# A change to a kernel

A Trainium2 kernel in Tile for eight cores. Each change is traced through the code before it is run; then its result is given, and at the end why.

## The inputs

From the reference program:

~~~python
kernel_name = 'mk_sandwich_d2_jaxref_r8_bdbc2e'
~~~

The reference program's inputs, by name, type and shape, before any split over the cores:

~~~text
L0_attn_hidden_states: bfloat16 [16, 256, 128]
L0_attn_Wq: bfloat16 [128, 128]
L0_attn_bq: bfloat16 [128]
L0_attn_Wk: bfloat16 [128, 128]
L0_attn_bk: bfloat16 [128]
L0_attn_Wv: bfloat16 [128, 128]
L0_attn_bv: bfloat16 [128]
L0_attn_Wo: bfloat16 [128, 128]
L0_attn_bo: bfloat16 [128]
L0_attn_ln_w: bfloat16 [128]
L0_attn_ln_b: bfloat16 [128]
L0_ffn_shared_w1: bfloat16 [512, 128]
L0_ffn_shared_w2: bfloat16 [128, 512]
L0_ffn_experts_w1: bfloat16 [8, 512, 128]
L0_ffn_experts_w2: bfloat16 [8, 128, 512]
L0_ffn_gate_w: bfloat16 [8, 128]
L1_attn_w_v: bfloat16 [128, 128]
L1_attn_b_v: bfloat16 [128]
L1_attn_w_wqk: bfloat16 [128, 256]
L1_attn_b_wqk: bfloat16 [256]
L1_attn_w_qk: bfloat16 [128, 256]
L1_attn_b_qk: bfloat16 [256]
L1_attn_w_out: bfloat16 [128, 128]
L1_attn_b_out: bfloat16 [128]
L1_attn_w_pos_embedding: bfloat16 [127]
L1_attn_pos_embedding: bfloat16 [511]
L1_ffn_Wr: bfloat16 [128, 16]
L1_ffn_Wg: bfloat16 [16, 128, 64]
L1_ffn_Wu: bfloat16 [16, 128, 64]
L1_ffn_Wd: bfloat16 [16, 64, 128]
L1_ffn_Sg: bfloat16 [128, 128]
L1_ffn_Su: bfloat16 [128, 128]
L1_ffn_Sd: bfloat16 [128, 128]
~~~

## The kernel

This version passes the check below. Lines that stand in the diff are not repeated here, as marked.

~~~python
# ... lines 1 to 7 stand in the diff
OP = mybir.AluOpType
AX = mybir.AxisListType
PSUM = bass.MemoryType.PSUM
EPS = 1e-5
NB = 2
S = 256
D = 128
NH = 16
# ... lines 16 to 123 stand in the diff
        self.rz = t([128, NB, 4, 32], F32, "rz")
        self.x1 = [t([128, 2, D], F32, f"xres{b}") for b in range(NB)]
# ... lines 126 to 135 stand in the diff
    def prep_w(self, e):
# ... lines 137 to 145 stand in the diff
        nc, wp = self.nc, self.wp
        st = wp.tile([128, n, 6], F32, name="bnst", tag=tag + "st")
        mv = wp.tile([128, n, 2], F32, name="bnmv", tag=tag + "mv")
        for i in range(n):
            nc.vector.bn_stats(st[:, i], y[:, i])
        for i in range(n):
            nc.vector.bn_aggr(mv[:, i], st[:, i])
        return mv
    def rstd(self, mv, tag):
        nc, wp = self.nc, self.wp
# ... lines 156 to 162 stand in the diff
        mv = self.stats(y, 2, "a")
        rs = self.rstd(mv, "a")
        t = wp.tile([128, 2, D], F32, name="lnt", tag="lnt")
        for i in range(2):
            nc.vector.tensor_scalar(t[:, i], y[:, i], mv[:, i, 0:1], rs[:, i:i + 1], OP.subtract, OP.mult)
        nc.vector.tensor_tensor(self.x1[b][:], t[:], x_in, OP.add)
    def ln(self, b):
        nc, wp = self.nc, self.wp
        mv = self.stats(self.x1[b], 2, "b")
        return mv, self.rstd(mv, "b")
# ... lines 173 to 197 stand in the diff
        nc.vector.reciprocal(rz, av[:, :, :, HD])
        nc.vector.tensor_tensor(out, av[:, :, :, 0:HD], rz.unsqueeze(3).broadcast_to([128, 2, NH, HD]), OP.mult)
    def transpose2(self, src, dst, tag):
# ... lines 201 to 207 stand in the diff
        T = 4
        x = self.x_bf[:].rearrange("p b i d -> p (b i) d")
        st = wp.tile([128, T, 6], F32, name="st0", bufs=1)
# ... lines 211 to 219 stand in the diff
        for b in range(NB):
            bs = slice(2 * b, 2 * b + 2)
            for i in (2 * b, 2 * b + 1):
                nc.vector.bn_stats(st[:, i], x[:, i])
                nc.vector.bn_aggr(mv[:, i], st[:, i])
            nc.scalar.activation(sd[:, 0, bs], mv[:, bs, 1], ACT.Sqrt, bias=bia[:, 0:1])
            nc.scalar.activation(sd[:, 1, bs], mv[:, bs, 1], ACT.Sqrt, bias=bia[:, 1:2], scale=1.0 + EPS)
            nc.vector.reciprocal(rs[:, :, bs], sd[:, :, bs])
            for i in (2 * b, 2 * b + 1):
# ... lines 229 to 235 stand in the diff
            qk = wp.tile([128, 2, 2 * D], BF, name="qk0")
            pss = []
# ... lines 238 to 244 stand in the diff
                nc.vector.reduce_sum(ss[:, i], sq[:].rearrange("p (h d) -> p h d", d=HD), axis=AX.X)
            nrm = wp.tile([128, 2, 32], F32, name="nrm0")
            nc.scalar.activation(nrm[:], ss[:], ACT.Sqrt)
            rn = wp.tile([128, 2, 32], F32, name="rn0")
            nc.vector.tensor_scalar(nrm[:], nrm[:], 1e-12, None, OP.max)
            nc.vector.reciprocal(rn[:], nrm[:])
            for i in range(2):
                nc.vector.tensor_tensor(qk[:, i].rearrange("p (h d) -> p h d", d=HD), pss[i][:, 0:2 * D].rearrange("p (h d) -> p h d", d=HD),
                                        rn[:, i].unsqueeze(2).broadcast_to([128, 32, HD]), OP.mult)
                nc.vector.tensor_copy(self.v1[0][b][:, i, :, 0:HD], pss[i][:, 2 * D:].rearrange("p (h d) -> p h d", d=HD))
# ... lines 255 to 269 stand in the diff
        av = self.attend(b, self.qT0[b], self.kz0[b], self.v1[0][b], 0)
        st = wp.tile([128, 2, NH, HD], BF, name="state", tag="state")
        self.normalise(av, self.rz[:, b, 0].rearrange("p (q h) -> p q h", q=2), st[:])
        sT = wp.tile([128, S], BF, name="stateT", tag="stateT")
        self.transpose2(st[:].rearrange("p q h d -> p q (h d)"), sT[:], "s")
        self.qT0[b] = sT
    def l0_step2(self, b):
        nc, wp = self.nc, self.wp
        av = self.attend(b, self.qT0[b], self.kz0[b], self.v1[0][b], 1)
        st = wp.tile([128, 2, NH, HD], BF, name="state2", tag="state")
        self.normalise(av, self.rz[:, b, 1].rearrange("p (q h) -> p q h", q=2), st[:])
        sT = wp.tile([128, S], BF, name="stateT2", tag="stateT")
        self.transpose2(st[:].rearrange("p q h d -> p q (h d)"), sT[:], "s")
        ops = self.pp.tile([128, 2, D], F32, name="ops", tag="ps")
        for i in range(2):
            nc.tensor.matmul(ops[:, i], sT[:, i * 128:(i + 1) * 128], self.wo[:], start=True, stop=True)
# ... lines 286 to 327 stand in the diff
        g2 = wp.tile([128, 2, 2], F32, name="g2", tag="g2")
        G = wp.tile([128, 2, 8], F32, name="G", tag="G")
        tmp = wp.tile([128, 2, 8], F32, name="Gt", tag="Gt")
        for i in range(2):
            nc.vector.max(m8[:, i], lg[:, i])
        nc.vector.tensor_tensor(dd[:], m8[:, :, 0], m8[:, :, 1], OP.subtract)
        th = wp.tile([128, 2], F32, name="th", tag="th")
        nc.scalar.activation(th[:], dd[:], ACT.Tanh, scale=0.5)
        nc.vector.tensor_scalar(g2[:, :, 0], th[:], 0.5, 0.5, OP.mult, OP.add)
        nc.vector.tensor_scalar(g2[:, :, 1], th[:], -0.5, 0.5, OP.mult, OP.add)
        for i in range(2):
# ... lines 339 to 351 stand in the diff
                    nc.tensor.matmul(yp[:, i], hs[:, c, i * 128:(i + 1) * 128], self.w2t[e][:, c], start=(c == 0), stop=(c == 3))
            if e == 8:
                nc.vector.tensor_copy(acc[:], yp[:])
# ... lines 355 to 386 stand in the diff
                for j in range(4):
                    for gg in range(2):
                        for hf in range(2):
                            r = slice(32 * (2 * gp + gg), 32 * (2 * gp + gg) + 32)
# ... lines 391 to 429 stand in the diff
        th = wp.tile([128, 2, 16], F32, name="th16", tag="th16")
        zs = wp.tile([128, 2], F32, name="zs", tag="zs")
        C = self.Cpad[b]
        for i in range(2):
            nc.vector.max(m8[:, i], lg[:, i])
        nc.vector.tensor_scalar(nm[:], m8[:, :, 0], -0.5, None, OP.mult)
        for i in range(2):
            nc.scalar.activation(th[:, i], lg[:, i], ACT.Tanh, bias=nm[:, i:i + 1], scale=0.5)
        nc.vector.tensor_scalar(th[:], th[:], -0.5, 0.5, OP.mult, OP.add)
        nc.vector.reciprocal(th[:], th[:])
        nc.vector.tensor_scalar(th[:], th[:], -1.0, None, OP.add)
        nc.vector.reduce_sum(zs[:], th[:], axis=AX.X)
        nc.vector.reciprocal(zs[:], zs[:])
        for i in range(2):
            nc.vector.tensor_scalar(lg[:, i], lg[:, i], m8[:, i, 1:2], zs[:, i:i + 1], OP.is_ge, OP.mult)
        nc.vector.tensor_tensor(C[:, :, 0:16], th[:], lg[:], OP.mult)
        CT = wp.tile([128, S], BF, name="CT", tag="CT")
        self.transpose2(C, CT[:], "c")
        Cb = wp.tile([128, 8, S], BF, name="Cb", tag="Cb")
        for q in range(4):
            ps = self.pp.tile([128, 2, S], F32, name="cbps", tag="ps")
# ... lines 451 to 464 stand in the diff
                nc.vector.tensor_tensor(h[:, c0:c1], gu[:, 1, 0:n], sg[:, 0:n], OP.mult)
            else:
                uc = wp.tile([128, 2, S], BF, name="uc", tag="uc", bufs=3)
                nc.vector.tensor_tensor(uc[:], gu[:, 1], Cb[:, c0:c1], OP.mult)
                nc.vector.tensor_tensor(h[:, c0:c1], uc[:], sg[:], OP.mult)
        for i in range(2):
            for c in range(9):
                nc.tensor.matmul(yp[:, i], h[:, c, i * 128:(i + 1) * 128], self.wd[:, c], start=(c == 0), stop=(c == 8))
        mv = self.stats(yp, 2, "a")
        rs = self.rstd(mv, "a")
        t = wp.tile([128, 2, D], F32, name="lnt2", tag="lnt")
        for i in range(2):
            nc.vector.tensor_scalar(t[:, i], yp[:, i], mv[:, i, 0:1], rs[:, i:i + 1], OP.subtract, OP.mult)
        nc.vector.tensor_tensor(mine, t[:], self.x1[b][:], OP.add)
def kernel(tc, ins, outs):
    nc = tc.nc
    out = outs[0]
    net = Net(tc, ins, outs)
# ... lines 483 to 508 stand in the diff
~~~

## The check

Each version is built for the chip and then run in the instruction-level simulator with its race detector on. The run must end, and the outputs must be finite and agree with the reference within bounds. A version can fail by a data race, a semaphore race, a deadlock, NaN or inf, wrong values, a read of memory that it has not written, or a refusal by the build. The simulator fills memory that was never written with NaN and refuses most reads of bytes that still belong to an earlier tile. Tile gives a tile its slot at its first write; tiles of one tag take their slots in the order in which the code first writes them, while other ready work may be reordered; a deadlock over slots is found when the kernel is built.

## Change 1, to the kernel above

~~~diff
--- before.py
+++ after.py
@@ -1,7 +1,7 @@
+import numpy as np
 import concourse.bass as bass
 import concourse.tile as tile
 from concourse import mybir
-from concourse.masks import make_identity
 F32 = mybir.dt.float32
 BF = mybir.dt.bfloat16
 ACT = mybir.ActivationFunctionType
@@ -16,108 +16,116 @@
 HD = 8
 def input_shard_spec():
     return {"L0_attn_hidden_states": (("core_a", "core_b", "hbm"), None, None)}
+def const_table():
+    p = np.arange(128)
+    bf = np.zeros((128, 384), np.float32)
+    bf[p, p] = 1.0
+    bf[0, 128:256] = 1.0
+    bf[p, 256 + 127 - p] = 1.0
+    words = (bf.view(np.uint32) >> 16).astype(np.uint16).view(np.float32)
+    rest = np.zeros((128, 8), np.float32)
+    rest[p, (p // HD) % 4] = 1.0
+    rest[:, 4:6] = -0.5
+    rest[:, 6] = EPS
+    rest[:, 7] = EPS * EPS
+    return np.concatenate([words, rest], axis=1)
 class Net:
     def __init__(self, tc, ins, outs):
         self.tc, self.nc, self.outs = tc, tc.nc, outs
+        self.xT, self.G, self.Cb, self.qk1 = [None] * NB, [None] * NB, [None] * NB, [None] * NB
         self.ins = {k: v[tuple(slice(None) for _ in v.shape)] for k, v in ins.items()}
     def load(self, cp):
         nc, ins = self.nc, self.ins
         t = lambda shape, dt, name: cp.tile(shape, dt, name=name)
+        sync, act, gp = nc.sync, nc.scalar, nc.gpsimd
         self.x_bf = t([128, NB, 2, D], BF, "x_bf")
         xin = ins["L0_attn_hidden_states"]
-        for b in range(NB):
-            nc.sync.dma_start(out=self.x_bf[:, b], in_=xin[b].rearrange("(i p) d -> p i d", p=128))
+        sync.dma_start(out=self.x_bf[:, 0], in_=xin[0].rearrange("(p i) d -> p i d", i=2))
         self.wqkv = t([128, 3, D], BF, "wqkv")
-        for i, n in enumerate(("Wq", "Wk", "Wv")):
-            nc.scalar.dma_start(out=self.wqkv[:, i], in_=ins["L0_attn_" + n][:, :])
+        self.cst = t([128, 200], F32, "cst")
+        act.dma_start(out=self.cst[:], in_=nc.inline_tensor(const_table(), name="const_table")[:, :])
+        self.lnwb = t([128, 2], BF, "lnwb")
         self.bqkv = t([128, 3 * D], BF, "bqkv")
         nc.vector.memset(self.bqkv[:], 0.0)
+        gp.dma_start(out=self.lnwb[:, 0:1], in_=ins["L0_attn_ln_w"].unsqueeze(1))
+        gp.dma_start(out=self.lnwb[:, 1:2], in_=ins["L0_attn_ln_b"].unsqueeze(1))
+        for i, n in enumerate(("Wq", "Wk", "Wv")):
+            (act, sync, act)[i].dma_start(out=self.wqkv[:, i], in_=ins["L0_attn_" + n][:, :])
+        sync.dma_start(out=self.x_bf[:, 1], in_=xin[1].rearrange("(p i) d -> p i d", i=2))
         for i, n in enumerate(("bq", "bk", "bv")):
-            nc.gpsimd.dma_start(out=self.bqkv[0:1, i * D:(i + 1) * D], in_=ins["L0_attn_" + n].unsqueeze(0))
-        self.lnwb = t([128, 2], BF, "lnwb")
-        for i, n in enumerate(("ln_w", "ln_b")):
-            nc.sync.dma_start(out=self.lnwb[:, i:i + 1], in_=ins["L0_attn_" + n].unsqueeze(1))
-        self.identf = t([128, 128], F32, "identf")
-        make_identity(nc, self.identf[:])
-        self.ident = t([128, 128], BF, "ident")
-        nc.vector.tensor_copy(self.ident[:], self.identf[:])
-        self.row0 = t([128, 128], BF, "row0")
-        nc.vector.memset(self.row0[:], 0.0)
-        nc.vector.memset(self.row0[0:1, :], 1.0)
-        self.maskf = t([128, 4], F32, "maskf")
-        nc.vector.reduce_sum(self.maskf[:], self.identf[:].rearrange("p (g j d) -> p j g d", g=4, j=4), axis=AX.XY)
+            sync.dma_start(out=self.bqkv[0:1, i * D:(i + 1) * D], in_=ins["L0_attn_" + n].unsqueeze(0))
+        cb = self.cst[:].bitcast(BF)
+        self.ident, self.row0, self.flip = cb[:, 0:128], cb[:, 128:256], cb[:, 256:384]
+        self.maskf = self.cst[:, 192:196]
+        self.nhalf = self.cst[:, 196:198]
+        self.epsc = self.cst[:, 198:200]
         self.selm = t([128, 4, S], BF, "selm")
-        nc.vector.tensor_copy(self.selm[:], self.maskf[:].unsqueeze(2).broadcast_to([128, 4, S]))
-        self.selc = t([128, 8, 128], BF, "selc")
-        nc.vector.tensor_copy(self.selc[:].rearrange("p c (a f) -> p (c a) f", a=2), self.identf[:, 0:16].unsqueeze(2).broadcast_to([128, 16, 64]))
-        self.Cpad = [t([128, 2, 128], BF, f"Cpad{b}") for b in range(NB)]
-        for b in range(NB):
-            nc.gpsimd.memset(self.Cpad[b][:], 0.0)
-        self.nhalf = t([128, 2], F32, "nhalf")
-        nc.vector.memset(self.nhalf[:], -0.5)
+        gp.tensor_copy(self.selm[:], self.maskf.unsqueeze(2).broadcast_to([128, 4, S]))
         self.v1 = []
         for layer in range(2):
             row = []
             for b in range(NB):
                 v = t([128, 2, NH, HD + 1], BF, f"v1_{layer}_{b}")
-                nc.gpsimd.memset(v[:], 1.0)
+                gp.memset(v[:], 1.0)
                 row.append(v)
             self.v1.append(row)
+        self.vlh = [t([128, 2, NH, 2, HD + 1], BF, f"vlh{b}") for b in range(NB)]
+        self.Cpad = [t([128, 2, 128], BF, f"Cpad{b}") for b in range(NB)]
         self.lnwbf = t([128, 2], F32, "lnwbf")
         nc.vector.tensor_copy(self.lnwbf[:], self.lnwb[:])
+        self.bo = t([128, D], BF, "bo")
+        sync.dma_start(out=self.bo[:], in_=ins["L0_attn_bo"].partition_broadcast(128))
         self.wo = t([128, D], BF, "wo")
-        nc.sync.dma_start(out=self.wo[:], in_=ins["L0_attn_Wo"][:, :])
-        self.bo = t([128, D], BF, "bo")
-        nc.gpsimd.dma_start(out=self.bo[:], in_=ins["L0_attn_bo"].partition_broadcast(128))
-        self.gw = t([128, D], BF, "gw")
-        nc.vector.memset(self.gw[:], 0.0)
-        nc.sync.dma_start(out=self.gw[0:8, :], in_=ins["L0_ffn_gate_w"][:, :])
+        sync.dma_start(out=self.wo[:], in_=ins["L0_attn_Wo"][:, :])
         self.w1n = t([128, 9, 4, D], BF, "w1n")
         self.w2n = t([128, 9, 512], BF, "w2n")
-        nc.sync.dma_start(out=self.w1n[:, 8], in_=ins["L0_ffn_shared_w1"].rearrange("(p c) d -> p c d", c=4))
-        nc.sync.dma_start(out=self.w2n[:, 8], in_=ins["L0_ffn_shared_w2"][:, :])
+        sync.dma_start(out=self.w1n[:, 8], in_=ins["L0_ffn_shared_w1"].rearrange("(p c) d -> p c d", c=4))
+        sync.dma_start(out=self.w2n[:, 8], in_=ins["L0_ffn_shared_w2"][:, :])
         for h in range(2):
             es = slice(4 * h, 4 * h + 4)
-            nc.sync.dma_start(out=self.w1n[:, es], in_=ins["L0_ffn_experts_w1"][es].rearrange("e (p c) d -> p e c d", c=4))
-            nc.sync.dma_start(out=self.w2n[:, es], in_=ins["L0_ffn_experts_w2"][es].rearrange("e d h -> d e h"))
+            sync.dma_start(out=self.w1n[:, es], in_=ins["L0_ffn_experts_w1"][es].rearrange("e (p c) d -> p e c d", c=4))
+            sync.dma_start(out=self.w2n[:, es], in_=ins["L0_ffn_experts_w2"][es].rearrange("e d h -> d e h"))
+        self.gw = t([128, D], BF, "gw")
+        gp.memset(self.gw[:], 0.0)
+        sync.dma_start(out=self.gw[0:8, :], in_=ins["L0_ffn_gate_w"][:, :])
+        for b in range(NB):
+            gp.memset(self.vlh[b][:], 0.0)
+            gp.memset(self.Cpad[b][:], 0.0)
+        self.selc = t([128, 8, 128], BF, "selc")
+        gp.tensor_copy(self.selc[:].rearrange("p c (a f) -> p (c a) f", a=2), self.ident[:, 0:16].unsqueeze(2).broadcast_to([128, 16, 64]))
         self.wv1 = t([128, D], BF, "wv1")
-        nc.sync.dma_start(out=self.wv1[:], in_=ins["L1_attn_w_v"][:, :])
+        sync.dma_start(out=self.wv1[:], in_=ins["L1_attn_w_v"][:, :])
         self.wwqk = t([128, 2 * D], BF, "wwqk")
-        nc.sync.dma_start(out=self.wwqk[:], in_=ins["L1_attn_w_wqk"][:, :])
+        sync.dma_start(out=self.wwqk[:], in_=ins["L1_attn_w_wqk"][:, :])
         self.wgqk = t([128, 2 * D], BF, "wgqk")
-        nc.sync.dma_start(out=self.wgqk[:], in_=ins["L1_attn_w_qk"][:, :])
+        sync.dma_start(out=self.wgqk[:], in_=ins["L1_attn_w_qk"][:, :])
         self.wout = t([128, D], BF, "wout")
-        nc.sync.dma_start(out=self.wout[:], in_=ins["L1_attn_w_out"][:, :])
+        sync.dma_start(out=self.wout[:], in_=ins["L1_attn_w_out"][:, :])
         self.b1v = t([128, D], BF, "b1v")
-        nc.gpsimd.dma_start(out=self.b1v[:], in_=ins["L1_attn_b_v"].partition_broadcast(128))
+        sync.dma_start(out=self.b1v[:], in_=ins["L1_attn_b_v"].partition_broadcast(128))
         self.b1o = t([128, D], BF, "b1o")
-        nc.gpsimd.dma_start(out=self.b1o[:], in_=ins["L1_attn_b_out"].partition_broadcast(128))
+        sync.dma_start(out=self.b1o[:], in_=ins["L1_attn_b_out"].partition_broadcast(128))
         bq4 = t([128, 8], BF, "bq4")
-        nc.gpsimd.dma_start(out=bq4[:, 0:2], in_=ins["L1_attn_b_wqk"].rearrange("(i p) -> p i", p=128))
-        nc.gpsimd.dma_start(out=bq4[:, 2:4], in_=ins["L1_attn_b_qk"].rearrange("(i p) -> p i", p=128))
-        nc.gpsimd.dma_start(out=bq4[:, 4:6], in_=ins["L1_attn_pos_embedding"][0:256].rearrange("(i p) -> p i", p=128))
+        sync.dma_start(out=bq4[:, 0:2], in_=ins["L1_attn_b_wqk"].rearrange("(i p) -> p i", p=128))
+        sync.dma_start(out=bq4[:, 2:4], in_=ins["L1_attn_b_qk"].rearrange("(i p) -> p i", p=128))
+        sync.dma_start(out=bq4[:, 4:6], in_=ins["L1_attn_pos_embedding"][0:256].rearrange("(i p) -> p i", p=128))
         for h in range(2):
-            nc.gpsimd.dma_start(out=bq4[h * 64:(h + 1) * 64, 6:7], in_=ins["L1_attn_w_pos_embedding"][0:64].unsqueeze(1))
+            sync.dma_start(out=bq4[h * 64:(h + 1) * 64, 6:7], in_=ins["L1_attn_w_pos_embedding"][0:64].unsqueeze(1))
         self.bq4r = bq4
         self.bq4 = t([128, 4], F32, "bq4f")
-        nc.vector.tensor_copy(self.bq4[:], bq4[:, 0:4])
-        self.flip = t([128, 128], BF, "flip")
-        nc.gpsimd.memset(self.flip[:], 0.0)
-        nc.gpsimd.affine_select(out=self.flip[:], in_=self.flip[:], compare_op=OP.not_equal, fill=1.0,
-                                base=-127, pattern=[[1, 128]], channel_multiplier=1)
         self.posb = t([128, 3], F32, "posb")
         self.wr = t([128, 16], BF, "wr")
-        nc.sync.dma_start(out=self.wr[:], in_=ins["L1_ffn_Wr"][:, :])
+        sync.dma_start(out=self.wr[:], in_=ins["L1_ffn_Wr"][:, :])
         self.wg = t([128, 18, 64], BF, "wg")
         self.wu = t([128, 18, 64], BF, "wu")
         self.wd = t([128, 9, D], BF, "wd")
         for w, n, s in ((self.wg, "Wg", "Sg"), (self.wu, "Wu", "Su")):
-            nc.sync.dma_start(out=w[:, 16:18].rearrange("p a f -> p (a f)"), in_=ins["L1_ffn_" + s][:, :])
-            nc.sync.dma_start(out=w[:, 0:16], in_=ins["L1_ffn_" + n].rearrange("e d f -> d e f"))
-        nc.sync.dma_start(out=self.wd[:, 8], in_=ins["L1_ffn_Sd"][:, :])
+            sync.dma_start(out=w[:, 16:18].rearrange("p a f -> p (a f)"), in_=ins["L1_ffn_" + s][:, :])
+            sync.dma_start(out=w[:, 0:16], in_=ins["L1_ffn_" + n].rearrange("e d f -> d e f"))
+        sync.dma_start(out=self.wd[:, 8], in_=ins["L1_ffn_Sd"][:, :])
         for h in range(2):
-            nc.sync.dma_start(out=self.wd[h * 64:(h + 1) * 64, 0:8],
-                              in_=ins["L1_ffn_Wd"].rearrange("(c two) f d -> two f c d", two=2)[h])
+            sync.dma_start(out=self.wd[h * 64:(h + 1) * 64, 0:8],
+                           in_=ins["L1_ffn_Wd"].rearrange("(c two) f d -> two f c d", two=2)[h])
         self.w1t = [t([128, 4, 128], BF, f"w1t{e}") for e in range(9)]
         self.w2t = [t([128, 4, 128], BF, f"w2t{e}") for e in range(9)]
         self.gwt = t([128, 8], BF, "gwt")
@@ -126,10 +134,11 @@
     def prep_small(self):
         nc = self.nc
         ps = self.pp.tile([128, 128], BF, name="prep_ps", tag="ps")
-        nc.tensor.transpose(ps[:], self.gw[:], self.ident[:])
+        nc.tensor.transpose(ps[:], self.gw[:], self.ident)
         nc.vector.tensor_copy(self.gwt[:], ps[:, 0:8])
         pf = self.pp.tile([128, 4], F32, name="flip_ps", tag="ps")
-        nc.tensor.matmul(pf[:, 0:3], self.flip[:], self.bq4r[:, 4:7], start=True, stop=True)
+        nc.tensor.matmul(pf[:, 0:3], self.flip, self.bq4r[:, 4:7], start=True, stop=True)
+        nc.vector.tensor_copy(self.bq4[:], self.bq4r[:, 0:4])
         nc.vector.tensor_copy(self.posb[:, 0:1], pf[:, 1:2])
         nc.vector.tensor_copy(self.posb[:, 1:2], pf[:, 0:1])
         nc.vector.tensor_copy(self.posb[:, 2:3], pf[:, 2:3])
@@ -137,9 +146,9 @@
         nc = self.nc
         ps = self.pp.tile([128, 2, 4, 128], BF, name="prepw_ps", tag="ps")
         for c in range(4):
-            nc.tensor.transpose(ps[:, 0, c], self.w1n[:, e, c], self.ident[:])
+            nc.tensor.transpose(ps[:, 0, c], self.w1n[:, e, c], self.ident)
         for c in range(4):
-            nc.tensor.transpose(ps[:, 1, c], self.w2n[:, e].rearrange("p (q c) -> p c q", c=4)[:, c], self.ident[:])
+            nc.tensor.transpose(ps[:, 1, c], self.w2n[:, e].rearrange("p (q c) -> p c q", c=4)[:, c], self.ident)
         nc.vector.tensor_copy(self.w1t[e][:], ps[:, 0])
         nc.vector.tensor_copy(self.w2t[e][:], ps[:, 1])
     def stats(self, y, n, tag):
@@ -156,7 +165,7 @@
         ve = wp.tile([128, 2], F32, name="ve", tag=tag + "ve")
         nc.vector.tensor_scalar(ve[:], mv[:, :, 1], EPS, None, OP.add)
         rs = wp.tile([128, 2], F32, name="rs", tag=tag + "rs")
-        nc.gpsimd.tensor_tensor(rs[:], ve[:], self.nhalf[:], OP.pow)
+        nc.gpsimd.tensor_tensor(rs[:], ve[:], self.nhalf, OP.pow)
         return rs
     def add_ln(self, b, y, x_in):
         nc, wp = self.nc, self.wp
@@ -173,25 +182,32 @@
     def attend(self, b, qT, kz, v1, slot, bias=None):
         nc = self.nc
         av = self.pp.tile([128, 2, NH, HD + 1], F32, name="av", tag="ps")
-        first = True
-        for kt in range(2):
-            for gp in range(2):
-                for jp in range(2):
-                    sim = self.bp.tile([128, 2, 2, S], F32, name="sim", tag="big")
-                    for jj in range(2):
-                        for gg in range(2):
-                            g, j = 2 * gp + gg, 2 * jp + jj
-                            r = slice(32 * g, 32 * g + 32)
-                            nc.tensor.matmul(sim[:, gg, jj], kz[r, j, kt * 128:(kt + 1) * 128], qT[r, :], start=True, stop=True)
-                    ex = self.wp.tile([128, 2, 2, S], BF, name="ex", tag="ex", bufs=4)
-                    nc.scalar.activation(ex[:], sim[:], ACT.Exp, bias=0.0 if bias is None else bias[:, kt:kt + 1])
-                    for gg in range(2):
-                        for jj in range(2):
-                            h = 4 * (2 * gp + gg) + 2 * jp + jj
-                            for qt in range(2):
-                                nc.tensor.matmul(av[:, qt, h], ex[:, gg, jj, qt * 128:(qt + 1) * 128], v1[:, kt, h],
-                                                 start=first, stop=True, skip_group_check=True)
-                                first = False
+        todo = []
+        state = {"first": True}
+        def weigh(kt, gp, jp, ex):
+            for gg in range(2):
+                for jj in range(2):
+                    h = 4 * (2 * gp + gg) + 2 * jp + jj
+                    for qt in range(2):
+                        nc.tensor.matmul(av[:, qt, h], ex[:, gg, jj, qt * 128:(qt + 1) * 128], v1[:, kt, h],
+                                         start=state["first"], stop=True, skip_group_check=True)
+                        state["first"] = False
+        for c in range(8):
+            kt, gp, jp = c // 4, c % 2, (c // 2) % 2
+            sim = self.bp.tile([128, 2, 2, S], F32, name="sim", tag="big")
+            for jj in range(2):
+                for gg in range(2):
+                    g, j = 2 * gp + gg, 2 * jp + jj
+                    r = slice(32 * g, 32 * g + 32)
+                    nc.tensor.matmul(sim[:, gg, jj], kz[r, j, kt * 128:(kt + 1) * 128], qT[r, :], start=True, stop=True)
+            ex = self.wp.tile([128, 2, 2, S], BF, name="ex", tag="ex", bufs=6)
+            nc.scalar.activation(ex[:], sim[:], ACT.Exp, bias=0.0 if bias is None else bias[:, kt:kt + 1])
+            todo.append((kt, gp, jp, ex))
+            if c % 2 and len(todo) > 2:
+                weigh(*todo.pop(0))
+                weigh(*todo.pop(0))
+        for w in todo:
+            weigh(*w)
         return av
     def normalise(self, av, rz, out):
         nc = self.nc
@@ -201,7 +217,7 @@
         nc = self.nc
         ps = self.pp.tile([128, 2, 128], BF, name="tp", tag="ps")
         for i in range(2):
-            nc.tensor.transpose(ps[:, i], src[:, i], self.ident[:])
+            nc.tensor.transpose(ps[:, i], src[:, i], self.ident)
         nc.vector.tensor_copy(dst, ps[:].rearrange("p i q -> p (i q)"))
     def start(self):
         nc, wp = self.nc, self.wp
@@ -211,9 +227,7 @@
         mv = wp.tile([128, T, 2], F32, name="mv0", bufs=1)
         sd = wp.tile([128, 2, T], F32, name="sd0", bufs=1)
         rs = wp.tile([128, 2, T], F32, name="rs0", bufs=1)
-        bia = wp.tile([128, 2], F32, name="bia0", bufs=1)
-        nc.vector.memset(bia[:, 0:1], EPS)
-        nc.vector.memset(bia[:, 1:2], EPS * EPS)
+        bia = self.epsc
         self.L = wp.tile([128, T, D], F32, name="L", bufs=1)
         xi = wp.tile([128, T, D], BF, name="xi", bufs=1)
         self.qT0, self.kz0 = [None] * NB, [None] * NB
@@ -229,7 +243,7 @@
                 nc.vector.tensor_scalar(xi[:, i], x[:, i], mv[:, i, 0:1], rs[:, 1, i:i + 1], OP.subtract, OP.mult)
             xps = self.pp.tile([128, 2, 128], BF, name="xps", tag="ps")
             for i in range(2):
-                nc.tensor.transpose(xps[:, i], xi[:, 2 * b + i], self.ident[:])
+                nc.tensor.transpose(xps[:, i], xi[:, 2 * b + i], self.ident)
             xT = wp.tile([128, S], BF, name="xT0")
             nc.vector.tensor_scalar(xT[:], xps[:].rearrange("p i q -> p (i q)"), self.lnwbf[:, 0:1], self.lnwbf[:, 1:2], OP.mult, OP.add)
             ss = wp.tile([128, 2, 32], F32, name="ss0")
@@ -238,7 +252,7 @@
             for i in range(2):
                 ps = self.pp.tile([128, 3 * D], F32, name="qkvps", tag="ps")
                 pss.append(ps)
-                nc.tensor.matmul(ps[:], self.row0[:], self.bqkv[:], start=True, stop=False)
+                nc.tensor.matmul(ps[:], self.row0, self.bqkv[:], start=True, stop=False)
                 nc.tensor.matmul(ps[:], xT[:, i * 128:(i + 1) * 128], self.wqkv[:].rearrange("p a d -> p (a d)"), start=False, stop=True)
                 sq = wp.tile([128, 2 * D], F32, name="sq0")
                 nc.scalar.activation(sq[:], ps[:, 0:2 * D], ACT.Square)
@@ -255,15 +269,17 @@
             tps = self.pp.tile([128, 2, 2, 128], BF, name="qkT", tag="ps")
             for a in range(2):
                 for i in range(2):
-                    nc.tensor.transpose(tps[:, a, i], qk[:, i, a * D:(a + 1) * D], self.ident[:])
+                    nc.tensor.transpose(tps[:, a, i], qk[:, i, a * D:(a + 1) * D], self.ident)
             qT = wp.tile([128, S], BF, name=f"qT0_{b}", bufs=1)
             kz = wp.tile([128, 4, S], BF, name=f"kz0_{b}", bufs=1)
-            nc.vector.tensor_copy(qT[:], tps[:, 0].rearrange("p i q -> p (i q)"))
+            nc.scalar.copy(qT[:], tps[:, 0].rearrange("p i q -> p (i q)"))
             kT = tps[:, 1].rearrange("p i q -> p (i q)")
             nc.vector.tensor_tensor(kz[:], kT.unsqueeze(1).broadcast_to([128, 4, S]), self.selm[:], OP.mult)
             self.qT0[b], self.kz0[b] = qT, kz
+        nm = wp.tile([128, T], F32, name="nm0", bufs=1)
+        nc.gpsimd.tensor_scalar(nm[:], mv[:, :, 0], -1.0, None, OP.mult)
         for i in range(T):
-            nc.vector.tensor_scalar(self.L[:, i], x[:, i], mv[:, i, 0:1], rs[:, 0, i:i + 1], OP.subtract, OP.mult)
+            nc.gpsimd.tensor_scalar(self.L[:, i], x[:, i], nm[:, i:i + 1], rs[:, 0, i:i + 1], OP.add, OP.mult)
             nc.gpsimd.tensor_tensor(self.L[:, i], self.L[:, i], self.bo[:], OP.add)
     def l0_step1(self, b):
         wp = self.wp
@@ -286,42 +302,43 @@
         y = wp.tile([128, 2, D], F32, name="y0", tag="y")
         nc.vector.tensor_tensor(y[:], ops[:], self.L[:, 2 * b:2 * b + 2], OP.add)
         self.add_ln(b, y, self.x_bf[:, b])
+        self.l0_gate(b)
     def normed_T(self, b, split):
         nc, wp = self.nc, self.wp
         mv, rs = self.ln(b)
         hi = wp.tile([128, 2, D], BF, name="xhi", tag="xhi")
-        n = 2 if split else 1
-        xT = wp.tile([128, n, S], BF, name="xTn", tag=f"xTn{n}")
-        ps = self.pp.tile([128, n, 2, 128], BF, name="xnps", tag="ps")
-        if split:
-            xn = wp.tile([128, 2, D], F32, name="xn", tag="xn")
-            lo = wp.tile([128, 2, D], BF, name="xlo", tag="xlo")
-            for i in range(2):
-                nc.vector.tensor_scalar(xn[:, i], self.x1[b][:, i], mv[:, i, 0:1], rs[:, i:i + 1], OP.subtract, OP.mult)
-            nc.vector.tensor_copy(hi[:], xn[:])
-            nc.vector.tensor_tensor(lo[:], xn[:], hi[:], OP.subtract)
-        else:
-            for i in range(2):
-                nc.vector.tensor_scalar(hi[:, i], self.x1[b][:, i], mv[:, i, 0:1], rs[:, i:i + 1], OP.subtract, OP.mult)
-        for i in range(2):
-            nc.tensor.transpose(ps[:, 0, i], hi[:, i], self.ident[:])
-        if split:
-            for i in range(2):
-                nc.tensor.transpose(ps[:, 1, i], lo[:, i], self.ident[:])
-        nc.vector.tensor_copy(xT[:], ps[:].rearrange("p n i q -> p n (i q)"))
-        return xT
+        xT = wp.tile([128, S], BF, name="xTn", tag="xTn")
+        ps = self.pp.tile([128, 2, 128], BF, name="xnps", tag="ps")
+        for i in range(2):
+            nc.vector.tensor_scalar(hi[:, i], self.x1[b][:, i], mv[:, i, 0:1], rs[:, i:i + 1], OP.subtract, OP.mult)
+            nc.tensor.transpose(ps[:, i], hi[:, i], self.ident)
+        if not split:
+            nc.vector.tensor_copy(xT[:].rearrange("p (q i) -> p i q", i=2), ps[:])
+            return xT
+        nc.vector.tensor_copy(xT[:], ps[:].rearrange("p i q -> p (i q)"))
+        nm = wp.tile([128, 2], F32, name="nmx", tag="nmx")
+        xn = wp.tile([128, 2, D], F32, name="xn", tag="xn")
+        lo = wp.tile([128, 2, D], BF, name="xlo", tag="xlo")
+        loT = wp.tile([128, S], BF, name="xloT", tag="xloT")
+        nc.gpsimd.tensor_scalar(nm[:], mv[:, :, 0], -1.0, None, OP.mult)
+        for i in range(2):
+            nc.gpsimd.tensor_scalar(xn[:, i], self.x1[b][:, i], nm[:, i:i + 1], rs[:, i:i + 1], OP.add, OP.mult)
+        nc.vector.tensor_tensor(lo[:], xn[:], hi[:], OP.subtract)
+        self.transpose2(lo, loT[:], "lo")
+        return xT, loT
     def gate_logits(self, xT, w, n, tag):
         nc = self.nc
         ps = self.pp.tile([128, 2, n], F32, name="glps", tag="ps")
         for i in range(2):
             for a in range(2):
-                nc.tensor.matmul(ps[:, i], xT[:, a, i * 128:(i + 1) * 128], w[:], start=(a == 0), stop=(a == 1))
+                nc.tensor.matmul(ps[:, i], xT[a][:, i * 128:(i + 1) * 128], w[:], start=(a == 0), stop=(a == 1))
         lg = self.wp.tile([128, 2, n], F32, name="lg", tag=tag)
         nc.vector.tensor_copy(lg[:], ps[:])
         return lg
-    def l0_ffn(self, b):
+    def l0_gate(self, b):
         nc, wp = self.nc, self.wp
         xT = self.normed_T(b, True)
+        self.xT[b] = xT[0]
         lg = self.gate_logits(xT, self.gwt, 8, "lg8")
         m8 = wp.tile([128, 2, 8], F32, name="m8", tag="m8")
         dd = wp.tile([128, 2], F32, name="dd", tag="dd")
@@ -339,13 +356,13 @@
             nc.vector.tensor_scalar(tmp[:, i], lg[:, i], m8[:, i, 0:1], g2[:, i, 0:1], OP.is_equal, OP.mult)
             nc.vector.tensor_scalar(G[:, i], lg[:, i], m8[:, i, 1:2], g2[:, i, 1:2], OP.is_equal, OP.mult)
         nc.vector.tensor_tensor(G[:], G[:], tmp[:], OP.add)
+        self.G[b] = G
+    def l0_ffn(self, b):
+        nc, wp = self.nc, self.wp
+        xT, G = self.xT[b], self.G[b]
         acc = wp.tile([128, 2, D], F32, name="facc", tag="facc")
-        for e in (8, 0, 1, 2, 3, 4, 5, 6, 7):
-            hp = self.bp.tile([128, 4, S], F32, name="hp", tag="big")
-            for c in range(4):
-                nc.tensor.matmul(hp[:, c], self.w1t[e][:, c], xT[:, 0], start=True, stop=True)
-            hs = wp.tile([128, 4, S], BF, name="hs", tag="hs", bufs=3)
-            nc.scalar.activation(hs[:], hp[:], ACT.Silu)
+        todo = []
+        def down(e, hs):
             yp = self.pp.tile([128, 2, D], F32, name="yp", tag="ps")
             for i in range(2):
                 for c in range(4):
@@ -355,32 +372,52 @@
             else:
                 for i in range(2):
                     nc.vector.scalar_tensor_tensor(acc[:, i], yp[:, i], G[:, i, e:e + 1], acc[:, i], OP.mult, OP.add)
+        for e in (8, 0, 1, 2, 3, 4, 5, 6, 7):
+            hp = self.bp.tile([128, 4, S], F32, name="hp", tag="big")
+            for c in range(4):
+                nc.tensor.matmul(hp[:, c], self.w1t[e][:, c], xT[:], start=True, stop=True)
+            hs = wp.tile([128, 4, S], BF, name="hs", tag="hs", bufs=4)
+            nc.scalar.activation(hs[:], hp[:], ACT.Silu)
+            todo.append((e, hs))
+            if len(todo) > 1:
+                down(*todo.pop(0))
+        down(*todo.pop(0))
         self.add_ln(b, acc, self.x1[b][:])
-    def l1_attn(self, b):
+        self.l1_pre(b)
+    def l1_pre(self, b):
         nc, wp = self.nc, self.wp
         xT = self.normed_T(b, False)
-        v1 = self.v1[1][b]
-        vp = self.pp.tile([128, 2, D], F32, name="v1ps", tag="ps")
-        for i in range(2):
-            nc.tensor.matmul(vp[:, i], xT[:, 0, i * 128:(i + 1) * 128], self.wv1[:], start=True, stop=True)
-        for i in range(2):
-            nc.vector.tensor_tensor(v1[:, i, :, 0:HD], vp[:, i].rearrange("p (h d) -> p h d", d=HD),
-                                    self.b1v[:].rearrange("p (h d) -> p h d", d=HD), OP.add)
-        qT, kz = [], []
-        for a, w in enumerate((self.wgqk, self.wwqk)):
+        v1, vlh = self.v1[1][b], self.vlh[b]
+        qT, kz = [None, None], [None, None]
+        for a, w in ((1, self.wwqk), (0, self.wgqk)):
             bi = 2 if a == 0 else 0
             pq = self.pp.tile([128, 2, S], F32, name="pq", tag="ps")
-            for c in range(2):
-                nc.tensor.matmul(pq[:, c], w[:, c * D:(c + 1) * D], xT[:, 0], start=True, stop=True)
+            for c in (1, 0):
+                nc.tensor.matmul(pq[:, c], w[:, c * D:(c + 1) * D], xT[:], start=True, stop=True)
+            kb = wp.tile([128, S], BF, name="kb", tag=f"kb{a}")
+            nc.vector.tensor_scalar(kb[:], pq[:, 1], self.bq4[:, bi + 1:bi + 2], None, OP.add)
             q = wp.tile([128, S], BF, name="q1", tag=f"q1{a}")
             nc.vector.tensor_scalar(q[:], pq[:, 0], self.bq4[:, bi:bi + 1], None, OP.add)
             k = wp.tile([128, 4, S], BF, name="k1", tag=f"k1{a}")
-            nc.vector.scalar_tensor_tensor(k[:], pq[:, 1].unsqueeze(1).broadcast_to([128, 4, S]), self.bq4[:, bi + 1:bi + 2],
-                                           self.selm[:], OP.add, OP.mult)
-            qT.append(q)
-            kz.append(k)
-        wav = [self.pp.tile([128, 2, NH, HD + 1], F32, name=f"wav{hf}", tag="ps") for hf in range(2)]
-        first = [True, True]
+            nc.vector.tensor_tensor(k[:], kb[:].unsqueeze(1).broadcast_to([128, 4, S]), self.selm[:], OP.mult)
+            qT[a], kz[a] = q, k
+            if a == 1:
+                vp = self.pp.tile([128, 2, D], F32, name="v1ps", tag="ps")
+                for i in range(2):
+                    nc.tensor.matmul(vp[:, i], xT[:, i * 128:(i + 1) * 128], self.wv1[:], start=True, stop=True)
+                for i in range(2):
+                    nc.vector.tensor_tensor(v1[:, i, :, 0:HD], vp[:, i].rearrange("p (h d) -> p h d", d=HD),
+                                            self.b1v[:].rearrange("p (h d) -> p h d", d=HD), OP.add)
+                for hf in range(2):
+                    hs = slice(hf * 64, (hf + 1) * 64)
+                    nc.gpsimd.tensor_copy(vlh[hs, :, :, hf], v1[hs])
+        self.qk1[b] = (qT, kz)
+    def l1_attn(self, b):
+        nc, wp = self.nc, self.wp
+        qT, kz = self.qk1[b]
+        v1, vlh = self.v1[1][b], self.vlh[b]
+        wav = self.pp.tile([128, NH, 2, HD + 1], F32, name="wav", tag="ps")
+        exs = []
         for gp in range(2):
             sim = self.bp.tile([128, 2, 2, 4, 64], F32, name="wsim", tag="big")
             for i in range(2):
@@ -391,39 +428,42 @@
                             w0 = i * 128 + hf * 64
                             nc.tensor.matmul(sim[hf * 64:(hf + 1) * 64, gg, i, j], kz[1][r, j, w0:w0 + 64], qT[1][r, w0:w0 + 64],
                                              start=True, stop=True)
-            ex = wp.tile([128, 2, 2, 4, 64], BF, name="wex", tag="ex", bufs=4)
+            ex = wp.tile([128, 2, 2, 4, 64], BF, name="wex", tag="ex", bufs=6)
             nc.scalar.activation(ex[:], sim[:], ACT.Exp, bias=self.posb[:, 2:3], scale=HD ** -0.5)
-            for hf in range(2):
-                hs = slice(hf * 64, (hf + 1) * 64)
+            exs.append(ex)
+        for gp in range(2):
+            for i in range(2):
                 for gg in range(2):
-                    for i in range(2):
-                        for j in range(4):
-                            h = 4 * (2 * gp + gg) + j
-                            nc.tensor.matmul(wav[hf][hs, i, h], ex[hs, gg, i, j], v1[hs, i, h],
-                                             start=first[hf], stop=True, skip_group_check=True)
-                            first[hf] = False
-        wo = wp.tile([128, 2, NH, HD], F32, name="wo1", tag="wo1")
-        rzw = self.rz[:, b, 3].rearrange("p (q h) -> p q h", q=2)
-        for hf in range(2):
-            hs = slice(hf * 64, (hf + 1) * 64)
-            nc.vector.reciprocal(rzw[hs], wav[hf][hs, :, :, HD])
-            nc.vector.tensor_tensor(wo[hs], wav[hf][hs, :, :, 0:HD], rzw[hs].unsqueeze(3).broadcast_to([64, 2, NH, HD]), OP.mult)
+                    for j in range(4):
+                        h = 4 * (2 * gp + gg) + j
+                        nc.tensor.matmul(wav[64 * i:64 * i + 64, h], exs[gp][:, gg, i, j], vlh[:, i, h].rearrange("p a d -> p (a d)"),
+                                         start=(gp + gg + j == 0), stop=True, skip_group_check=True)
+        rzw = self.rz[:, b, 3].rearrange("p (f h) -> p h f", f=2)
+        wst = wp.tile([128, 2, NH, HD], BF, name="wst", tag="wst")
+        nc.vector.reciprocal(rzw, wav[:, :, :, HD])
+        nc.vector.tensor_tensor(wst[:].rearrange("p f h d -> p h f d"), wav[:, :, :, 0:HD], rzw.unsqueeze(3).broadcast_to([128, NH, 2, HD]), OP.mult)
+        wps = self.pp.tile([128, 2, 128], BF, name="wtp", tag="ps")
+        for f in range(2):
+            nc.tensor.transpose(wps[:, f], wst[:, f].rearrange("p h d -> p (h d)"), self.ident)
+        wT = wp.tile([128, S], BF, name="wT", tag="wT")
+        nc.vector.tensor_copy(wT[:].rearrange("p (i f q) -> p f i q", i=2, f=2), wps[:].rearrange("p f (i q) -> p f i q", i=2))
         av = self.attend(b, qT[0], kz[0], v1, 2, bias=self.posb)
-        go = wp.tile([128, 2, NH, HD], F32, name="go1", tag="go1")
-        self.normalise(av, self.rz[:, b, 2].rearrange("p (q h) -> p q h", q=2), go[:])
         st = wp.tile([128, 2, NH, HD], BF, name="state3", tag="state")
-        nc.vector.tensor_tensor(st[:], go[:], wo[:], OP.add)
+        self.normalise(av, self.rz[:, b, 2].rearrange("p (q h) -> p q h", q=2), st[:])
         sT = wp.tile([128, S], BF, name="stateT3", tag="stateT")
         self.transpose2(st[:].rearrange("p q h d -> p q (h d)"), sT[:], "s")
         ops = self.pp.tile([128, 2, D], F32, name="ops1", tag="ps")
         for i in range(2):
-            nc.tensor.matmul(ops[:, i], sT[:, i * 128:(i + 1) * 128], self.wout[:], start=True, stop=True)
+            for a, z in enumerate((wT, sT)):
+                nc.tensor.matmul(ops[:, i], z[:].rearrange("p (q i) -> p i q", i=2)[:, i], self.wout[:], start=(a == 0), stop=(a == 1))
         y = wp.tile([128, 2, D], F32, name="y1", tag="y")
         nc.vector.tensor_tensor(y[:], ops[:], self.b1o[:].unsqueeze(1).broadcast_to([128, 2, D]), OP.add)
         self.add_ln(b, y, self.x1[b][:])
-    def l1_ffn(self, b, mine):
+        self.l1_gate(b)
+    def l1_gate(self, b):
         nc, wp = self.nc, self.wp
         xT = self.normed_T(b, True)
+        self.xT[b] = xT[0]
         lg = self.gate_logits(xT, self.wr, 16, "lg16")
         m8 = wp.tile([128, 2, 8], F32, name="m8b", tag="m8")
         nm = wp.tile([128, 2], F32, name="nm", tag="nm")
@@ -451,14 +491,18 @@
             for cc in range(2):
                 nc.tensor.matmul(ps[:, cc], self.selc[:, 2 * q + cc], CT[:], start=True, stop=True)
             nc.vector.tensor_copy(Cb[:, 2 * q:2 * q + 2], ps[:])
+        self.Cb[b] = Cb
+    def l1_ffn(self, b, mine):
+        nc, wp = self.nc, self.wp
+        xT, Cb = self.xT[b], self.Cb[b]
         yp = self.pp.tile([128, 2, D], F32, name="yp1", tag="ps")
         h = wp.tile([128, 9, S], BF, name="h1", tag="h1")
         for (c0, c1) in ((8, 9), (0, 2), (2, 4), (4, 6), (6, 8)):
             n = c1 - c0
             gu = self.bp.tile([128, 2, 2, S], F32, name="gu", tag="big")
             for c in range(c0, c1):
-                nc.tensor.matmul(gu[:, 0, c - c0], self.wg[:, 2 * c:2 * c + 2].rearrange("p a f -> p (a f)"), xT[:, 0], start=True, stop=True)
-                nc.tensor.matmul(gu[:, 1, c - c0], self.wu[:, 2 * c:2 * c + 2].rearrange("p a f -> p (a f)"), xT[:, 0], start=True, stop=True)
+                nc.tensor.matmul(gu[:, 0, c - c0], self.wg[:, 2 * c:2 * c + 2].rearrange("p a f -> p (a f)"), xT[:], start=True, stop=True)
+                nc.tensor.matmul(gu[:, 1, c - c0], self.wu[:, 2 * c:2 * c + 2].rearrange("p a f -> p (a f)"), xT[:], start=True, stop=True)
             sg = wp.tile([128, 2, S], BF, name="sg", tag="sg", bufs=3)
             nc.scalar.activation(sg[:, 0:n], gu[:, 0, 0:n], ACT.Silu)
             if c0 == 8:
@@ -483,26 +527,25 @@
     with tc.sbuf_pool(name="const", bufs=1) as cp:
         net.load(cp)
         mine = cp.tile([128, NB, 2, D], BF, name="mine")
-        every = cp.tile([128, 8, NB * 2 * D], BF, name="every")
-        with tc.sbuf_pool(name="work", bufs=2) as wp, tc.psum_pool(name="big", bufs=2) as bp, tc.psum_pool(name="ps", bufs=4) as pp:
+        every = [cp.tile([128, 8, 2 * D], BF, name=f"every{b}") for b in range(NB)]
+        with tc.sbuf_pool(name="work", bufs=2) as wp, tc.psum_pool(name="big", bufs=3) as bp, tc.psum_pool(name="ps", bufs=2) as pp:
             net.wp, net.bp, net.pp = wp, bp, pp
             net.start()
             for b in range(NB):
                 net.l0_step1(b)
             net.prep_small()
+            for b in range(NB):
+                net.l0_step2(b)
             for e in (8, 0, 1, 2, 3, 4, 5, 6, 7):
                 net.prep_w(e)
-            for b in range(NB):
-                net.l0_step2(b)
             for b in range(NB):
                 net.l0_ffn(b)
             for b in range(NB):
                 net.l1_attn(b)
             for b in range(NB):
                 net.l1_ffn(b, mine[:, b])
-        with tc.collective(replica_groups=[list(range(8))], shared_outs=[every[:]], sems=1) as cc:
-            (recv,) = cc.sems
-            cc.remote_dma_broadcast_einops(every[:], mine[:].rearrange("p b i d -> p (b i d)"), remote_sem=recv, repeat="R p f -> S p R f")
-            cc.wait_inc(recv, 16, acquire=[every[:]])
-        nc.sync.dma_start(out=out[:, :, :].rearrange("(r b) (i p) d -> p r b i d", r=8, p=128),
-                          in_=every[:].rearrange("p r (b i d) -> p r b i d", b=NB, i=2))
+                with tc.collective(replica_groups=[list(range(8))], shared_outs=[every[b][:]], sems=1) as cc:
+                    (recv,) = cc.sems
+                    cc.remote_dma_broadcast_einops(every[b][:], mine[:, b].rearrange("p i d -> p (i d)"), remote_sem=recv, repeat="R p f -> S p R f")
+                    cc.wait_inc(recv, 16, acquire=[every[b][:]])
+                nc.sync.dma_start(out=out[:, :, :].rearrange("(r b) (p i) d -> b p r (i d)", b=NB, i=2)[b], in_=every[b][:])
~~~

### Trace

1. Inventory, in diff order.
 - Imports: numpy replaces `make_identity`. `const_table` packs bf16 identity, row0 and flip plus 8 fp32 columns.
 - `load`: `cst`, new `vlh`, token order "(p i)", DMA queues moved, several fills moved to GpSimd.
 - `prep_small`, `prep_w`, `rstd`: constants become views.
 - `attend`: chunk order and delayed `weigh`, `ex` bufs 6.
 - `start`: `epsc` bias, `qT` by ScalarE, `L` by GpSimd.
 - `l0_step2`, `l0_gate`, `normed_T`: one tag `xTn`, separate `xloT`.
 - `l0_ffn`: delayed `down`, `hs` bufs 4.
 - `l1_pre`, `l1_attn`: `vlh`, one `wav`, `wst`, `wT`. `l1_gate`, `l1_ffn`: split.
 - `kernel`: `big` 3, `ps` 2, two collectives, `every[b]`.

2. Constants. `bf.view(np.uint32) >> 16` turns 1.0 into 0x3f80. 384 halves make 192 fp32 words, and 8 more give 200, the width of `cst`. As bf16 there are 400 columns: 0:128, 128:256 and 256:384 are the three matrices; fp32 192:196 is the mask, 196:198 is -0.5, 198:200 is EPS and EPS². The old mask summed the identity with j=(p//8)%4, and `(p // HD) % 4` is the same. The old flip put 1 at p+f=127; the new column is 127-p. One DMA writes all of `cst` before its readers, so no column is unwritten.

3. Other fills. `bqkv` is zeroed and row 0 loaded, and row0 selects it. `gw` is zeroed before rows 0:8 arrive. `bq4` column 7 stays unwritten, but reads are 0:4 and 4:7. `self.bq4` is now written in `prep_small`, before `l1_pre`. `vlh` and `Cpad` are zeroed whole. The GpSimd operands here are all SBUF, so its lack of a PSUM port is respected.

4. PSUM space. `big` tiles are 2*2*256*4 = 4096 B, two banks; three make six. The largest `ps` tile is 2048 B (`prepw_ps`, `cbps`), one bank; two make two. The sum is exactly eight banks.

5. Can two `ps` slots deadlock? In `start`, `xps` is read, then both `qkvps` are live; their last reads (`qk`, `v1` copies) stand before `tps`. In `l1_pre`: pq, vp, pq, each read by its own Vector lines. In `l1_attn`, `wav` is read out by `wst` before `wps` and then `av`. In `l1_ffn`, `yp1` is first written after the loop, which uses only `big`. At most two are needed at once.

6. `attend`. c=0: (kt 0, gp 0, jp 0); c=1: gp 1; at c=3 there are four entries and two leave; c=5 and c=7 repeat this; two remain at the end. Four live `ex` fit six slots. The first `weigh` carries start=True over 128 partitions; its clearing of the bank comes before every other `av` write. The later columns find a clear bit and overwrite, and kt=1 accumulates. Chunk kt=0 is c 0..3, so each head sees both kt. The two row groups gg write different banks of `sim`, 2 KiB apart.

7. Work tags with two slots. `xTn`: the two `l0_gate` tiles live until their `l0_ffn`. `l1_pre(0)` takes the slot after `l0_ffn(0)`'s matmuls; `l1_pre(1)` comes after `l0_ffn(1)`; by `l1_gate(0)` the `l1_pre(0)` tile is already consumed. `G`, `Cb`, `q1{a}`, `k1{a}` hold exactly two. `stateT` in `l0_step2(0)` replaces `qT0[0]` after its `attend`. In `l0_ffn` at most two `hs` are pending against four. No cycle appears.

8. Token order. Loading puts token 2p+i at (p, i). Layer 0 attention has no position bias, and keys and values share the order. For layer 1 `xT[:].rearrange("p (q i) -> p i q", i=2)` places it at column 2q+i, natural order, which windows and `posb` need. `v1`, `qT`, `kz` are then natural. Before `wout`, the same rearrangement picks columns 2q+i into partition q, matching `x1`. The output view "(p i)" restores it; with i, d adjacent, (i d) is contiguous.

9. Window attention. `wsim` puts key half hf on partitions 64hf.., columns the 64 queries of that half. `vlh[hs, :, :, hf]` is filled and the rest is zero, so `ex[:, gg, i, j]` (K=128, M=64) against 18 columns gives, for each f, only keys of half f. The output sits at partition 64i+q, h, f. Is start safe? gp=gg=j=0 fires once for each i, clearing quadrants 0-1 and then 2-3. Other heads use disjoint columns. `wav` spans 16*18*4 = 1152 B. The output view is [64, 2, 9] against an [128, 18] operand: 18 elements each, and the 2 and 9 are contiguous. The Trainium skill does not say how the builder compares these shapes; a refusal is not shown.

10. `wst`: `rzw` is [128,16,2], matching `wav[:, :, :, HD]`; the multiply has three free dims and only one PSUM input, as VectorE requires. `wps[:, f]` columns are (i q), and the `wT` copy places i*128+f*64+q, the natural token. `wT` and `sT` then accumulate with a=0 start and a=1 without, each i finishing before the next i's start clears the bank. Summing before projection or after is equal.

11. Gate path. `hi` rounds on VectorE; `xn` on GpSimd uses x+(-m), the same value, and `lo` is their difference. `gate_logits` indexes the tuple. `kb` rounds before a 0/1 mask, giving the same `k`. `L` reads `mv` and `rs`, written for all four tiles by then.

12. `prep_w` now follows `l0_step2` but precedes `l0_ffn`, its first reader. `gwt` comes from `prep_small`, before `l0_gate`.

13. Collectives. Trip b=0 sends `mine[:, 0]` while `l1_ffn(1)` writes `mine[:, 1]`, disjoint bytes. `every[0]` and `every[1]` are separate tiles, and each wait acquires its own before its out DMA. Could a fast core's second broadcast meet a slow core's first wait? Each block asks for its own `sems=1`, and the wait remains 16 for one broadcast from each of eight cores. Whether both blocks get one physical semaphore is not printed, so this stays a residual risk, not a finding.

14. Forecast. No definite fault emerged. The riskiest new access is `wav` with its two partition halves in one bank, closed by `start=(gp + gg + j == 0)` together with the quadrant-wise clear. The repeated collective and the [64, 2, 9] output shape remain the doubts. The version is expected to pass.

Verdict before the run: it passes the check (chance of passing: 74 in 100).

### Result

The version passed the check.

## Why change 1 passed

A near version read memory that it had not written, or went out of bounds:

~~~text
concourse.bass_interp.WorkerFailure: Worker process crashed during simulation: 1 (exit code 1), 2 (exit code 1), 3 (exit code 1), 4 (exit code 1), 5 (exit code 1), 6 (exit code 1), 7 (exit code 1), 8 (exit code 1)
Worker 1 raised RuntimeError: Attempt to read data for sbuf tensor gwt_201 (id: 58) accessed memory that's uninitialized
(The other workers' errors are in this exception's `raised`, and on stderr.)
~~~

From that version to this one:

~~~diff
--- before.py
+++ after.py
@@ -534,7 +534,7 @@
             for b in range(NB):
                 net.l0_step1(b)
+            net.prep_small()
             for b in range(NB):
                 net.l0_step2(b)
-            net.prep_small()
             for e in (8, 0, 1, 2, 3, 4, 5, 6, 7):
                 net.prep_w(e)
~~~

The easiest place to break is the new call at the end of `l0_step2`, `self.l0_gate(b)`. It runs `self.gate_logits(xT, self.gwt, 8, "lg8")`, whose matmuls take `w[:]`, that is `gwt`, as the moving operand. Before the change this happened in `l0_ffn`, after all preparation; now it happens at the end of `l0_step2`, ahead of the `prep_w` loop. `gwt` is not filled in `load`, which only allocates it. Its one printed writer is `nc.vector.tensor_copy(self.gwt[:], ps[:, 0:8])` in `prep_small`.

The passing version keeps `net.prep_small()` above the loop of `net.l0_step2(b)`, so the write is traced first and Tile makes the matmul wait for it. The near version has the same call below that loop. There the first gate matmul is traced with no earlier writer, so no dependency can protect it. The message names exactly this tile: "sbuf tensor gwt_201" with "memory that's uninitialized". The deciding rule, that a matmul's moving operand may not be memory never written, is the checker's, shown by the message.

`prep_w` may stay below the loop, because `w1t` and `w2t` are first read in `l0_ffn`. What the near version would compute on a chip is not run.

The trace in hindsight. The forecast was right. Step 12 decided it: "`gwt` comes from `prep_small`, before `l0_gate`" is the order that the near version breaks. It was stated in one line, and step 14 ranked `wav` as riskiest instead.

The pass settles two doubts for the checker: the builder accepts the [64, 2, 9] output against the 18-column operand (step 9), and two collectives, each with a wait of 16, raise no semaphore race (step 13). Eight senders adding 2 each make that 16. Step 13 left open whether both blocks share a semaphore; the pass does not say which. Neither doubt is settled for a chip by this.

To carry over. When a stage is pulled forward into an earlier call, list each prepared tile that it reads and check that the call which fills that tile is still traced before the new first read.
